# A change to a kernel

A Trainium2 kernel in raw Bass. Each change is traced through the code before it is run; then its result is given, and at the end why.

## The inputs

From the reference program:

~~~python
kernel_name = 'mk_seq_preln_d2_jaxref_r4_5b9f25'
~~~

The reference program's inputs, by name, type and shape:

~~~text
L0_attn_x: float32 [2, 2048, 256]
L0_attn_norm_w: float32 [256]
L0_attn_norm_b: float32 [256]
L0_attn_W_in: float32 [256, 1024]
L0_attn_conv_w: float32 [512, 1, 4]
L0_attn_conv_b: float32 [512]
L0_attn_W_x: float32 [512, 96]
L0_attn_W_dt: float32 [64, 512]
L0_attn_b_dt: float32 [512]
L0_attn_A_log: float32 [512, 16]
L0_attn_D: float32 [512]
L0_attn_W_out: float32 [512, 256]
L0_ffn_sim_matrix: float32 [256, 16]
L0_ffn_gates: float32 [16]
L0_ffn_q_proj: float32 [16, 256, 64]
L0_ffn_k_proj: float32 [16, 256, 64]
L0_ffn_v_proj: float32 [16, 256, 64]
L0_ffn_o_proj: float32 [16, 64, 256]
L1_attn_Wq: float32 [256, 256]
L1_attn_bq: float32 [256]
L1_attn_Wk: float32 [64, 256]
L1_attn_bk: float32 [64]
L1_attn_Wv: float32 [64, 256]
L1_attn_bv: float32 [64]
L1_attn_Wo: float32 [256, 256]
L1_attn_bo: float32 [256]
L1_ffn_q_proj_w: float32 [128, 256]
L1_ffn_router_w: float32 [48, 128]
L1_ffn_aux_keys: float32 [1024, 128]
L1_ffn_aux_values: float32 [1024, 256]
L1_ffn_reliability_mask: float32 [1024]
L1_ffn_unc_w1: float32 [64, 256]
L1_ffn_unc_b1: float32 [64]
L1_ffn_unc_w2: float32 [1, 64]
L1_ffn_unc_b2: float32 [1]
L1_ffn_gate_w1: float32 []
L1_ffn_gate_bias: float32 []
~~~

## The kernel

This version passes the check below. Parts that the changes do not touch are left out, as marked.

~~~python
import numpy as np
import concourse.bass as bass
from concourse import mybir
from contextlib import ExitStack
FP32 = mybir.dt.float32
BF16 = mybir.dt.bfloat16
ALU = mybir.AluOpType
ACT = mybir.ActivationFunctionType
AXIS_X = mybir.AxisListType.X
ds = bass.ds
B, L, D = 2, 2048, 256
T = B * L
TILE = 128
NT = T // TILE
CH = 512
TPC = CH // TILE
NCH = T // CH
# ... lines 18 to 22 left out
class Chain:
    def __init__(self, eng, sem, base=0):
        self.eng, self.sem, self.base, self.n = eng, sem, base, 0
# ... lines 26 to 28 left out
    def wait(self):
        self.eng.wait_ge(self.sem, self.base + self.n)
# ... lines 31 to 70 left out
NE, HD = 16, 64
# ... lines 72 to 99 left out
def mamba_front(nc, a, following):
# ... lines 101 to 108 left out
    with Scope(nc, "front") as s:
# ... lines 110 to 141 left out
        with nc.Block() as block:
# ... lines 143 to 314 left out
            def _(act):
                def move_in(c):
                    act.wait_ge(xnT_psum, c + 1)
                    at_least(act, z_psum, (c - 1) * NDI)
                    for k in range(KD):
                        nc.scalar.activation(xnT[:, c % 2, k, :], pT[:, k, :], ACT.Identity, bias=norm_b[:, k:k + 1], scale=norm_w[:, k:k + 1]).then_inc(xnT_ready, 1)
# ... lines 321 to 337 left out
                def softplus(c):
                    act.wait_ge(dt_read, (c + 1) * NDI)
                    nc.scalar.preload_act_table_set("natural_log_exp_and_others")
                    for m in range(NDI):
                        nc.scalar.activation(sp_log[:, m, :], sp_log[:, m, :], ACT.Exp, scale=-1.0).then_inc(exp_ready, 1)
                    for m in range(NDI):
                        act.wait_ge(exp_ready, c * NDI + m + 1)
                        nc.scalar.activation(sp_log[:, m, :], sp_log[:, m, :], ACT.Ln, bias=1.0).then_inc(log_ready, 1)
# ... lines 346 to 352 left out
                for c in range(NCH):
# ... lines 354 to 373 left out
                    for m in range(NDI):
                        act.wait_ge(dt_relu, c * NDI + m + 1)
                        nc.scalar.activation(sp_log[:, m, :], pXZ[:, at_dt(c, m) % RING, :], ACT.Abs, bias=b_dt[:, m:m + 1]).then_inc(dt_read, 1)
# ... lines 377 to 380 left out
                nc.scalar.activation(following.decay[:], following.decay[:], ACT.Copy, scale=-1.0).then_inc(following.decay_ready, 1)
# ... lines 382 to 453 left out
def selective_scan(nc, a, p, following):
# ... lines 455 to 462 left out
    with Scope(nc, "scan") as s:
# ... lines 464 to 483 left out
        with nc.Block() as block:
# ... lines 485 to 535 left out
            def _(act):
                def evacuate(i):
# ... lines 538 to 541 left out
                    nc.scalar.activation(hcT[:, i % NHC, :], hT[:, i % 2, :], ACT.Copy, scale=c_t[:, u * TPC + tile, n:n + 1]).then_inc(hc_ready, 1)
                act.wait_ge(decay_ready, 2)
                for k in range(LAST * NDI):
# ... lines 545 to 549 left out
                    nc.scalar.activation(abar[:, k % 2, :], delta[u % 2][:, m, :], ACT.Exp, scale=decay[:, m, n:n + 1]).then_inc(abar_ready, 1)
                    if k == 1:
                        for i in range(NDI):
                            nc.scalar.activation(diag[:, i, :], ident[:], ACT.Copy, scale=a_log[:, i, NS:NS + 1]).then_inc(diag_ready, 1)
# ... lines 554 to 672 left out
    ch = Chain(dve, p.ln_step, c * LN_STEPS + TPC)
# ... lines 674 to 724 left out
def expert_front(nc, a, p, following):
    with Scope(nc, "moe") as s:
# ... lines 727 to 732 left out
        ones, mhalf = s.sb("ones", [128, 128]), s.sb("mhalf", [128, NE])
# ... lines 734 to 747 left out
        pX = s.ps("pX", [128, CH])
# ... lines 749 to 753 left out
        const_set, simsq_ready, sim_psum, eps_ready, pow_sim, sim_ready, sig_ready = (s.sem(n) for n in (
            "const_set", "simsq_ready", "sim_psum", "eps_ready", "pow_sim", "sim_ready", "sig_ready"))
# ... lines 756 to 768 left out
        with nc.Block() as block:
# ... lines 770 to 812 left out
            def _(pool):
# ... lines 814 to 816 left out
                nc.gpsimd.memset(mhalf[:], -0.5).then_inc(const_set, 1)
                nc.gpsimd.memset(ones[:], 1.0).then_inc(const_set, 1)
                pool.wait_ge(const_set, 2)
# ... lines 820 to 827 left out
            def _(dve):
                def add_x(c, j0):
# ... lines 830 to 834 left out
                    for j in (j0, j0 + 1):
                        dve.wait_ge(x1_psum, c * TPC + j + 1)
                        nc.vector.tensor_tensor(x1[:, j, :], pX[:, (j % 2) * D:(j % 2 + 1) * D], xr[:, j, :], ALU.add).then_inc(x1_ready, 1)
# ... lines 838 to 865 left out
                def gate_a(c):
# ... lines 867 to 872 left out
                    for j in range(TPC):
                        nc.vector.scalar_tensor_tensor(logit[:, j, :], pX[:, j * NE:(j + 1) * NE], inv_norm[:, j:j + 1], gate_sig[:], ALU.mult, ALU.subtract).then_inc(lg_read, 1)
# ... lines 875 to 964 left out
            def _(act):
# ... lines 966 to 984 left out
                def move_rw(c):
                    act.wait_ge(rw_psum, c + 1)
                    at_least(act, rw_out, c * 16)
                    nc.scalar.activation(rwT[:], pX[0:TPC * NE, D:D + 128], ACT.Copy).then_inc(rwT_ready, 1)
                act.wait_ge(aux_in, 32)
                nc.scalar.activation(gate_sig[:], gate_sig[:], ACT.Sigmoid).then_inc(sig_ready, 1)
# ... lines 991 to 1003 left out
            def _(pe):
                def head_x(c, j0):
# ... lines 1006 to 1013 left out
                    for j in (j0, j0 + 1):
                        for m in range(NDI):
                            last = nc.tensor.matmul(pX[:, (j % 2) * D:(j % 2 + 1) * D], yT[:, m, j * 128:(j + 1) * 128], w_out[:, m, :], start=(m == 0), stop=(m == NDI - 1))
# ... lines 1017 to 1024 left out
                def logits(c):
                    pe.wait_ge(xT_ready, (c + 1) * KD)
                    pe.wait_ge(x1_ready, (c + 1) * TPC)
                    for j in range(TPC):
                        for k in range(KD):
                            last = nc.tensor.matmul(pX[:, j * NE:(j + 1) * NE], xT[:, c % 2, k, j * 128:(j + 1) * 128], sim[:, k, :], start=(k == 0), stop=(k == KD - 1))
# ... lines 1031 to 1044 left out
                def turn_rw(c):
                    pe.wait_ge(rw_ready, c + 1)
                    nc.tensor.transpose(pX[0:TPC * NE, D:D + 128], rw[:, c % 2, :, :].rearrange("p j e -> p (j e)"), ident[:]).then_inc(rw_psum, 1)
                pe.wait_ge(const_set, 2)
                pe.wait_ge(simsq_ready, 1)
                for k in range(KD):
                    last = nc.tensor.matmul(pQK[:, 0:NE], ones[:], sim_sq[:, k, :], start=(k == 0), stop=(k == KD - 1))
# ... lines 1052 to 1081 left out
def causal_attention(nc, a, p, following):
# ... lines 1083 to 1091 left out
    with Scope(nc, "causal") as s:
# ... lines 1093 to 1103 left out
        (s_psum, masked, max_ready, nmax_ready, exp_done, pT_psum, act_moved, dve_moved, attn_psum, rsum_ready, mix_ready, o_psum, x_ready) = (
            s.sem(n) for n in ("s_psum", "masked", "max_ready", "nmax_ready", "exp_done", "pT_psum", "act_moved", "dve_moved", "attn_psum",
# ... lines 1106 to 1113 left out
        with nc.Block() as block:
# ... lines 1115 to 1144 left out
            def _(dve):
                def peak(u):
                    qt = u % QT
                    dve.wait_ge(s_psum, u + 1)
# ... lines 1149 to 1192 left out
            def _(act):
                def exponent(u):
# ... lines 1195 to 1197 left out
                    nc.scalar.activation(probs[:, u % 2, 0:n], pS[:, 0:n], ACT.Exp, bias=nmax[:, u:u + 1], scale=SCALE, accum_out=ssum[:, u:u + 1]).then_inc(exp_done, 1)
# ... lines 1199 to 1212 left out
            def _(pe):
                def scores(u):
                    b, qt = divmod(u, QT)
                    if qt == 0:
                        pe.wait_ge(qk_in[b], 64)
                    at_least(pe, exp_done, u)
                    n = (qt + 1) * 128
                    for kc in range(GROUPS[u]):
                        k0, w, h = kc * CH, min(CH, n - kc * CH), kc % 2 * HD
                        last = nc.tensor.matmul(pS[:, k0:k0 + w], qT[h:h + HD, b, qt * 128:(qt + 1) * 128], kT[h:h + HD, b, kc // 2 * CH:kc // 2 * CH + w], start=True, stop=True)
                    last.then_inc(s_psum, 1)
# ... lines 1224 to 1252 left out
                scores(0)
                pe.wait_ge(ident_in, 16)
                for u in range(UNITS):
                    if u + 1 < UNITS:
                        scores(u + 1)
# ... lines 1258 to 1514 left out
BOT, RD, NK, TOP, UH = 128, 48, 1024, 8, 64
# ... lines 1516 to 1547 left out
def full_attention(nc, a, p, following):
# ... lines 1549 to 1576 left out
    with Scope(nc, "attn") as s:
# ... lines 1578 to 1606 left out
        with nc.Block() as block:
# ... lines 1608 to 1673 left out
            def _(act):
# ... lines 1675 to 1687 left out
                def body(bg, pair, par, first, last):
                    for qc in range(QC):
                        u = bg * QC + qc
                        start, end = first and qc == 0, last and qc == QC - 1
                        for kt in range(KT):
                            for item in step_items(kt):
                                if gone(item, start, end):
                                    continue
                                if item[0] == "e":
# ... lines 1697 to 1700 left out
                                    nc.scalar.activation(probs[:, kt % 4, h, :], pE[:, bank(item), :], ACT.Exp, scale=SCALE).then_inc(exp_done, 1)
# ... lines 1702 to 1843 left out
def key_lookup(nc, a, p):
    KV = NK // 128
    GONE = -3.0e38
    with Scope(nc, "look") as s:
        ident, w_o, b_o, w_q, w_r, keysT, values = p.ident, p.w_o, p.b_o, p.w_q, p.w_r, p.keysT, p.values
        w_u1, b_u1, w_u2, scalars, rk, ctx, x2 = p.w_u1, p.b_u1, p.w_u2, p.scalars, p.rk, p.ctx, p.x2
        ones, mhalf = s.sb("ones", [128, 128]), s.sb("mhalf", [128, TPC])
# ... lines 1851 to 1855 left out
        top, ntop = s.sb("top", [128, 2, TOP]), s.sb("ntop", [128, 2])
        top8, ntop8, e8, w8 = s.sb("top8", [128, 2, TOP]), s.sb("ntop8", [128, 2]), s.sb("e8", [128, 2, TOP]), s.sb("w8", [128, 2, TOP])
        sum8, inv8 = s.sb("sum8", [128, 2]), s.sb("inv8", [128, 2])
        slot = s.sb("slot", [128, 1])
        place = s.sb("place", [128, 2, TOP], mybir.dt.uint32)
        rows = s.sb("rows", [128, 2, TOP, D])
# ... lines 1862 to 1866 left out
        var_v, tmp_v, logv, gate = (s.sb(n, [128, NT]) for n in ("var_v", "tmp_v", "logv", "gate"))
# ... lines 1868 to 1871 left out
        pL, pX = s.ps("pL", [128, CH]), s.ps("pX", [128, CH])
        o_in, q_in, rest_in, c_in = p.o_in, p.q_in, p.rest_in, p.c_in
        dve_sem, const_set, biased, var_ready, rstd_ready = (s.sem(n) for n in ("dve_sem", "const_set", "biased", "var_ready", "rstd_ready"))
# ... lines 1875 to 1877 left out
        s_psum, ntop_ready, left_ready, exp_ready, weight_ready, look_psum, look_ready = (s.sem(n) for n in (
            "s_psum", "ntop_ready", "left_ready", "exp_ready", "weight_ready", "look_psum", "look_ready"))
        rk_psum, rk_moved, logv_ready, lsum_ready, lsum_psum, learn_ready, unc_ready, gate_ready, var_all = (s.sem(n) for n in (
            "rk_psum", "rk_moved", "logv_ready", "lsum_ready", "lsum_psum", "learn_ready", "unc_ready", "gate_ready", "var_all"))
# ... lines 1882 to 1884 left out
        rows_in = [s.sem(f"rows_in_{i}") for i in range(2)]
# ... lines 1886 to 1889 left out
        with nc.Block() as block:
            @block.sync
            def _(sp):
                sp.wait_ge(p.ctx_out, 16 * NCH * NKV)
                with sp.Fori(1, NCH) as c:
                    sp.wait_ge(x3_ready, c * TPC)
                    load_lookup_x(sp, a, p, c)
                for c in range(NCH):
                    sp.wait_ge(out_ready, (c + 1) * TPC)
                    sp.dma_start(out_view[:, c * TPC:(c + 1) * TPC, :], result[:, c % 4, :, :]).then_inc(out_done[c % 4], 16)
                for sem in out_done:
                    sp.wait_ge(sem, 16 * (NCH // 4))
            @block.gpsimd
            def _(pool):
                nc.gpsimd.memset(mhalf[:], -0.5).then_inc(const_set, 1)
                nc.gpsimd.memset(ones[:], 1.0).then_inc(const_set, 1)
                pool.wait_ge(const_set, 2)
                pool.wait_ge(o_in, 16 * O_LOADS)
                def bias(c):
                    pool.wait_ge(c_in, (c + 1) * 32)
                    nc.gpsimd.tensor_tensor(x2[:], x2[:], b_o[:].unsqueeze(1).broadcast_to([128, TPC, D]), ALU.add).then_inc(biased, 1)
                def root(c):
                    pool.wait_ge(var_ready, c + 1)
                    nc.gpsimd.tensor_tensor(rstd[:], var[:], mhalf[:], ALU.pow).then_inc(rstd_ready, 1)
                def keep(c):
                    pool.wait_ge(xh_ready, c + 1)
                    nc.gpsimd.tensor_tensor(sum_all[:, c * TPC:(c + 1) * TPC, :], x3[:], xh[:], ALU.add).then_inc(sum_kept, 1)
                def gather(o, first, end):
                    if first == 0:
                        pool.wait_ge(place_ready, o + 1)
                        at_least(pool, rows_summed, o - 1)
                    for k in range(first, end):
                        nc.gpsimd.indirect_dma_start(rows[:, o % 2, k, :], None, a["values"], bass.IndirectOffsetOnAxis(place[:, o % 2, k:k + 1], 0)).then_inc(rows_in[o % 2], 16)
                bias(0)
                root(0)
                bias(1)
                keep(0)
                for c in range(NCH):
                    gather(2 * c, 0, 3)
                    if c + 1 < NCH:
                        root(c + 1)
                    gather(2 * c, 3, TOP)
                    if c + 1 < NCH:
                        keep(c + 1)
                    if c + 2 < NCH:
                        bias(c + 2)
                    gather(2 * c + 1, 0, TOP)
            TILE_MARKS = 2
            STAT_MARKS = TPC + 7
            @block.vector
            def _(dve):
                def add(c, hlf):
                    if hlf == 0:
                        dve.wait_ge(biased, c + 1)
                        at_least(dve, sum_kept, c)
                    dve.wait_ge(x3_psum, c * 2 + hlf + 1)
                    for j in (2 * hlf, 2 * hlf + 1):
                        nc.vector.tensor_tensor(x3[:, j, :], pX[:, (j % 2) * D:(j % 2 + 1) * D], x2[:, j, :], ALU.add).then_inc(x3_ready, 1)
                def measure(c, base):
                    ch = Chain(dve, dve_sem, base)
                    dve.wait_ge(x3_ready, (c + 1) * TPC)
                    for j in range(TPC):
                        ch.mark(nc.vector.bn_stats(st[:, j, 0:6], x3[:, j, :]))
                    ch.wait()
                    me, mo, ve, vo = (st[:, :, k] for k in (1, 4, 2, 5))
                    mean, diff = st[:, :, 6], st[:, :, 7]
                    ch.mark(nc.vector.tensor_tensor(diff, me, mo, ALU.subtract))
                    ch.mark(nc.vector.tensor_tensor(mean, me, mo, ALU.add))
                    ch.step(nc.vector.tensor_tensor(var[:], ve, vo, ALU.add))
                    ch.mark(nc.vector.tensor_tensor(diff, diff, diff, ALU.mult))
                    ch.mark(nc.vector.tensor_scalar(mean, mean, 0.5, None, ALU.mult))
                    ch.step(nc.vector.tensor_scalar(var[:], var[:], 1.0 / D, None, ALU.mult))
                    ch.step(nc.vector.scalar_tensor_tensor(spread[:, ds(c * TPC, TPC)], diff, 0.25, var[:], ALU.mult, ALU.add))
                    nc.vector.tensor_scalar(var[:], spread[:, ds(c * TPC, TPC)], EPS, None, ALU.add).then_inc(var_ready, 1)
                    assert ch.n == STAT_MARKS
                def normalize(c):
                    dve.wait_ge(rstd_ready, c + 1)
                    at_least(dve, xh_psum, c)
                    for j in range(TPC):
                        ins = nc.vector.tensor_scalar(xh[:, j, :], x3[:, j, :], st[:, j, 6:7], rstd[:, j:j + 1], ALU.subtract, ALU.mult)
                    ins.then_inc(xh_ready, 1)
# ... lines 1971 to 1981 stand in the diff
                    nc.vector.match_replace(out=left[:, b, :], in_to_replace=top[:, b, :], in_values=pS[:, 0, :], imm_value=GONE).then_inc(left_ready, 1)
                    assert ch.n == TILE_MARKS
                def weigh(c, j):
                    o, b = 2 * c + j // 2, j // 2 % 2
                    dve.wait_ge(exp_ready, o + 1)
                    at_least(dve, wt_psum, o - 1)
                    nc.vector.scalar_tensor_tensor(weight[:, b, :], left[:, b, :], GONE, expd[:, b, :], ALU.is_equal, ALU.mult, accum_out=wsum[:, b:b + 1]).then_inc(weight_ready, 1)
# ... lines 1989 to 1997 stand in the diff
                    nc.vector.tensor_scalar(ntop8[:, b:b + 1], top8[:, b, 0:1], -1.0, None, ALU.mult).then_inc(ntop8_ready, 1)
                    nc.vector.max_index(place[:, b, :], top8[:, b, :], pS[:, 1, :]).then_inc(place_ready, 1)
                def weigh_rows(c, j):
                    o, b = 2 * c + j // 2, j // 2 % 2
                    dve.wait_ge(exp8_ready, o + 1)
                    nc.vector.reciprocal(inv8[:, b:b + 1], sum8[:, b:b + 1]).then_inc(inv8_ready, 1)
                    dve.wait_ge(inv8_ready, o + 1)
                    nc.vector.tensor_scalar(w8[:, b, :], e8[:, b, :], inv8[:, b:b + 1], None, ALU.mult).then_inc(w8_ready, 1)
                def sum_rows(c, j):
                    o, b = 2 * c + j // 2, j // 2 % 2
                    dve.wait_ge(prods_ready, o + 1)
                    nc.vector.tensor_tensor(rows[:, b, 0:4, :], rows[:, b, 0:4, :], rows[:, b, 4:8, :], ALU.add).then_inc(halved, 1)
                    dve.wait_ge(halved, 2 * o + 1)
                    nc.vector.tensor_tensor(rows[:, b, 0:2, :], rows[:, b, 0:2, :], rows[:, b, 2:4, :], ALU.add).then_inc(halved, 1)
                    dve.wait_ge(halved, 2 * o + 2)
                    nc.vector.tensor_tensor(look_all[:, ds(c * TPC + j, 1), :], rows[:, b, 0:1, :], rows[:, b, 1:2, :], ALU.add).then_inc(rows_summed, 1)
                def variances(ch):
                    ch.step(nc.vector.tensor_scalar(tmp_v[:], spread[:], EPS, None, ALU.add))
                    ch.step(nc.vector.reciprocal(tmp_v[:], tmp_v[:]))
                    nc.vector.tensor_tensor(var_v[:], spread[:], tmp_v[:], ALU.mult).then_inc(var_all, 1)
                def gate_input(ch):
                    dve.wait_ge(lsum_psum, 1)
                    ch.step(nc.vector.tensor_scalar(logsum[:], pX[:, 0:1], 1.0 / T, 1e-6, ALU.mult, ALU.add))
                    ch.step(nc.vector.reciprocal(logsum[:], logsum[:]))
                    ch.step(nc.vector.tensor_scalar(logv[:], logv[:], logsum[:, 0:1], 0.5, ALU.mult, ALU.mult))
                    dve.wait_ge(unc_ready, 1)
                    ch.step(nc.vector.scalar_tensor_tensor(gate[:], gate[:], 2.5, logv[:], ALU.mult, ALU.add))
                    nc.vector.tensor_scalar(gate[:], gate[:], 0.0, 5.0, ALU.max, ALU.min).then_inc(unc_ready, 1)
                def results(c):
                    dve.wait_ge(look_ready, (c + 1) * TPC // 2)
                    dve.wait_ge(rows_summed, (c + 1) * TPC // 2)
                    dve.wait_ge(sum_kept, c + 1)
                    if c >= 4:
                        dve.wait_ge(out_done[c % 4], 16)
                    for j in range(TPC):
                        n = c * TPC + j
                        nc.vector.scalar_tensor_tensor(result[:, c % 4, j, :], look_all[:, n, :], gate[:, n:n + 1], sum_all[:, n, :], ALU.mult, ALU.add).then_inc(out_ready, 1)
                dve.wait_ge(o_in, 16 * O_LOADS)
                nc.vector.tensor_tensor(rq_one[:], ident[:, RD:RD + 1], ident[:, HIGH + RD:HIGH + RD + 1], ALU.add).then_inc(one_set, 1)
                marks = 0
                add(0, 0)
                add(0, 1)
                measure(0, marks)
                marks += STAT_MARKS
                normalize(0)
                for i in range(2):
                    dve.wait_ge(rk_psum, i + 1)
                    nc.vector.tensor_copy(rk[HIGH * i:HIGH * i + RD, :], (pX, pL)[i][HIGH * i:HIGH * i + RD, :]).then_inc(rk_moved, 1)
                dve.wait_ge(qr_psum, 1)
                nc.vector.tensor_copy(w_qr[:], pL[:, 0:D].rearrange("p (k n) -> p k n", k=KD)).then_inc(qr_ready, 1)
                def body(c, first, ahead, base):
                    pick(c, 0, base)
                    base = base + TILE_MARKS
                    if ahead:
                        add(c + 1, 0)
                    place_top(c, 1)
                    learned(c)
                    if ahead:
                        add(c + 1, 1)
                        measure(c + 1, base)
                        base = base + STAT_MARKS
                    weigh(c, 0)
                    if ahead:
                        normalize(c + 1)
                    weigh_rows(c, 1)
                    if not first:
                        sum_rows(c - 1, 3)
                    pick(c, 2, base)
                    place_top(c, 3)
                    weigh(c, 2)
                    sum_rows(c, 1)
                    weigh_rows(c, 3)
                PER = STAT_MARKS + 2 * TILE_MARKS
                body(0, True, True, marks)
                marks += PER
                with dve.Fori(1, NCH - 1) as c:
                    body(c, False, True, marks + (c - 1) * PER)
                marks += (NCH - 2) * PER
# ... lines 2076 to 2097 stand in the diff
                sum_rows(last, 3)
                results(last)
            @block.scalar
            def _(act):
                def move(arrived, moved, n, dst):
                    act.wait_ge(arrived, n + 1)
                    for k in range(2):
                        ins = nc.scalar.activation(dst(k), pT[:, k, :], ACT.Copy)
                    ins.then_inc(moved, 1)
                def move_ctx(c):
                    move(ctx_psum, ctx_moved, c, lambda k: ctxT[:, k, :])
                def move_xh(c):
                    at_least(act, h1_psum, c)
                    move(xh_psum, xh_moved, c, lambda k: xT[:, k, :])
                def move_weights(o):
                    at_least(act, look_psum, o)
                    move(wt_psum, wt_moved, o, lambda k: weightT[:, 4 * k:4 * k + 4, :])
                def move_rq(c, par):
                    act.wait_ge(rq_psum, c + 1)
                    at_least(act, s_psum, (c - 1) * TPC)
                    nc.scalar.activation(rq[:, par, :], pX[:], ACT.Identity, bias=rq_one[:, 0:1], scale=float(RD) ** -0.5).then_inc(rq_ready, 1)
                def hidden(c):
                    act.wait_ge(h1_psum, c + 1)
                    at_least(act, learn_psum, c)
                    nc.scalar.activation(h1[:], pL[0:UH, :], ACT.Gelu, bias=b_u1[:, 0:1]).then_inc(h1_ready, 1)
                def expo(c, j):
                    o, b = 2 * c + j // 2, j // 2 % 2
                    act.wait_ge(ntop_ready, o + 1)
                    act.wait_ge(left_ready, o + 1)
                    at_least(act, weight_ready, o - 1)
                    nc.scalar.activation(expd[:, b, :], pS[:, 0, :], ACT.Exp, bias=ntop[:, b:b + 1]).then_inc(exp_ready, 1)
                def expo_rows(c, j):
                    o, b = 2 * c + j // 2, j // 2 % 2
                    act.wait_ge(ntop8_ready, o + 1)
                    nc.scalar.activation(e8[:, b, :], top8[:, b, :], ACT.Exp, bias=ntop8[:, b:b + 1], accum_out=sum8[:, b:b + 1]).then_inc(exp8_ready, 1)
                def scale_rows(c, j):
                    o, b = 2 * c + j // 2, j // 2 % 2
                    act.wait_ge(w8_ready, o + 1)
                    act.wait_ge(rows_in[b], (c + 1) * 16 * TOP)
                    for k in range(TOP):
                        ins = nc.scalar.activation(rows[:, b, k, :], rows[:, b, k, :], ACT.Copy, scale=w8[:, b, k:k + 1])
                    ins.then_inc(prods_ready, 1)
                def finish(c, j):
                    o, b = 2 * c + j // 2, j // 2 % 2
                    act.wait_ge(winv_ready, o + 1)
                    act.wait_ge(look_psum, o + 1)
                    nc.scalar.activation(look_all[:, ds(c * TPC + j, 1), :], pL[:, 0:D], ACT.Copy, scale=winv[:, b:b + 1]).then_inc(look_ready, 1)
                move_ctx(0)
                move_xh(0)
                act.wait_ge(one_set, 1)
                move_rq(0, 0)
                move_ctx(1)
                act.wait_ge(rest_in, 16 * REST_LOADS)
                hidden(0)
                def body(c, first, ahead, npar):
                    expo(c, 0)
                    expo_rows(c, 1)
                    if not first:
                        scale_rows(c - 1, 3)
                        finish(c - 1, 2)
                    if ahead:
                        move_xh(c + 1)
                    move_weights(2 * c)
                    if ahead:
                        move_rq(c + 1, npar)
                    expo(c, 2)
                    if ahead == 2:
                        move_ctx(c + 2)
                    scale_rows(c, 1)
                    expo_rows(c, 3)
                    finish(c, 0)
                    if ahead:
                        hidden(c + 1)
                    move_weights(2 * c + 1)
                body(0, True, 2, 1)
                with act.Fori(0, NCH // 2 - 2) as pair:
                    for par in range(2):
                        body(pair * 2 + 1 + par, False, 2, par)
                body(NCH - 3, False, 2, 0)
                body(NCH - 2, False, 1, 1)
                last = NCH - 1
                act.wait_ge(var_all, 1)
# ... lines 2180 to 2194 stand in the diff
                finish(last, 2)
                scale_rows(last, 3)
            @block.tensor
            def _(pe):
                def flip(src, arrived):
                    for i in range(8):
                        last = nc.tensor.transpose(pT[:, i // 4, (i % 4) * 128:(i % 4 + 1) * 128], src(i // 4, i % 4), ident[:])
                    last.then_inc(arrived, 1)
                def flip_ctx(c):
                    pe.wait_ge(c_in, (c + 1) * 32)
                    flip(lambda k, j: ctx[:, j, k * 128:(k + 1) * 128], ctx_psum)
                def flip_xh(c):
                    pe.wait_ge(xh_ready, c + 1)
                    flip(lambda k, j: xh[:, j, k * 128:(k + 1) * 128], xh_psum)
                def flip_weights(c, j):
                    o, b = 2 * c + j // 2, j // 2 % 2
                    pe.wait_ge(weight_ready, o + 1)
                    flip(lambda k, i: weight[:, b, (4 * k + i) * 128:(4 * k + i + 1) * 128], wt_psum)
                def x3_pair(c, hlf):
                    if hlf == 0:
                        pe.wait_ge(ctx_moved, c + 1)
                    else:
                        pe.wait_ge(x3_ready, c * TPC + 2)
                    for j in (2 * hlf, 2 * hlf + 1):
                        for k in range(KD):
                            last = nc.tensor.matmul(pX[:, (j % 2) * D:(j % 2 + 1) * D], ctxT[:, k, j * 128:(j + 1) * 128], w_o[:, k, :], start=(k == 0), stop=(k == KD - 1))
                    last.then_inc(x3_psum, 1)
                def project(c):
                    pe.wait_ge(xh_moved, c + 1)
                    pe.wait_ge(x3_ready, (c + 1) * TPC)
                    for k in range(KD):
                        last = nc.tensor.matmul(pX[:], w_qr[:, k, :], xT[:, k, :], start=(k == 0), stop=(k == KD - 1))
                    last.then_inc(rq_psum, 1)
                def widen(c):
                    at_least(pe, look_ready, 2 * c - 1)
                    for k in range(KD):
                        last = nc.tensor.matmul(pL[0:UH, :], w_u1[:, k, :], xT[:, k, :], start=(k == 0), stop=(k == KD - 1))
                    last.then_inc(h1_psum, 1)
                def learn(c):
                    pe.wait_ge(h1_ready, c + 1)
                    for j in range(TPC):
                        last = nc.tensor.matmul(pL[:, j:j + 1], h1[:, j * 128:(j + 1) * 128], w_u2[:], start=True, stop=True)
                    last.then_inc(learn_psum, 1)
                def scores(c, j, cpar):
                    o, b = 2 * c + j // 2, j % 2
                    if b:
                        at_least(pe, place_ready, o)
                    else:
                        at_least(pe, exp_ready, o)
                        at_least(pe, left_ready, o)
                    for i in range(NK // CH):
                        last = nc.tensor.matmul(pS[:, b, i * CH:(i + 1) * CH], rq[HIGH * i:HIGH * i + RD + 1, cpar, j * 128:(j + 1) * 128], rk[HIGH * i:HIGH * i + RD + 1, :], start=True, stop=True)
                    last.then_inc(s_psum, 1)
                def lookup(c, j):
                    o = 2 * c + j // 2
                    pe.wait_ge(wt_moved, o + 1)
                    at_least(pe, look_ready, o)
                    if j == 2:
                        pe.wait_ge(learn_ready, min(c + 2, NCH) if isinstance(c, int) else c + 2)
                    for k in range(KV):
                        last = nc.tensor.matmul(pL[:, 0:D], weightT[:, k, :], values[:, k, :], start=(k == 0), stop=(k == KV - 1))
                    last.then_inc(look_psum, 1)
                pe.wait_ge(o_in, 16 * O_LOADS)
                flip_ctx(0)
                x3_pair(0, 0)
                x3_pair(0, 1)
                pe.wait_ge(x3_ready, TPC)
                pe.wait_ge(q_in, 16 * Q_LOADS)
                for i in range(2):
                    nc.tensor.matmul((pX, pL)[i][:], w_r[:], keysT[:, i * CH:(i + 1) * CH], start=True, stop=True).then_inc(rk_psum, 1)
                flip_xh(0)
                pe.wait_ge(rk_moved, 2)
                for k in range(KD):
                    last = nc.tensor.matmul(pL[:, k * 128:(k + 1) * 128], w_q[:, k * 128:(k + 1) * 128], w_r[:], start=True, stop=True)
                last.then_inc(qr_psum, 1)
                pe.wait_ge(qr_ready, 1)
                project(0)
                pe.wait_ge(xh_moved, 1)
                flip_ctx(1)
                pe.wait_ge(rq_ready, 1)
                scores(0, 0, 0)
                x3_pair(1, 0)
                scores(0, 1, 0)
                pe.wait_ge(rest_in, 16 * REST_LOADS)
                widen(0)
                learn(0)
# ... lines 2281 to 2287 stand in the diff
                        scores(c, 3, cpar)
                        at_least(pe, wt_moved, 2 * c)
                        if first:
                            pe.wait_ge(ctx_moved, 2)
                        flip_xh(c + 1)
                        pe.wait_ge(xh_moved, c + 2)
                    else:
                        pe.wait_ge(wt_moved, 2 * c)
                    flip_weights(c, 0)
# ... lines 2297 to 2306 stand in the diff
                    lookup(c, 0)
                    if ahead:
                        pe.wait_ge(rq_ready, c + 2)
                        scores(c + 1, 0, 1 - cpar)
                    if ahead == 2:
                        x3_pair(c + 2, 0)
                    if ahead:
                        widen(c + 1)
                        scores(c + 1, 1, 1 - cpar)
                    if ahead == 2:
                        pe.wait_ge(ctx_moved, c + 3)
                    else:
                        pe.wait_ge(wt_moved, 2 * c + 1)
                    flip_weights(c, 2)
                    if ahead:
                        learn(c + 1)
                    else:
                        lookup(c, 2)
                body(0, True, 2, 0)
                with pe.Fori(0, NCH // 2 - 2) as pair:
                    for par in range(2):
                        body(pair * 2 + 1 + par, False, 2, 1 - par)
                body(NCH - 3, False, 2, 1)
                body(NCH - 2, False, 1, 0)
                body(NCH - 1, False, 0, 1)
        s.clear(p)
def build_program(nc, inputs, out):
    a = dict(inputs)
    a["out"] = out
    for name, shape, dt in (("xr", (T, D), FP32), ("uT", (DI, T), FP32), ("gT", (DI, T), FP32), ("dT", (DI, T), FP32),
                            ("BC", (2 * NS, T), FP32), ("yT", (DI, T), FP32),
                            ("x1", (T, D), FP32), ("rwT", (T // TILE * NE, TILE), FP32), ("qkT", (2 * HD, T), FP32), ("v0", (T, HD), FP32),
                            ("x2", (T, D), FP32), ("q_parts", (3, D, T), BF16), ("k_parts", (3, KVD, T), BF16), ("v1", (T, KVD), FP32),
                            ("ctx", (T, D), FP32)):
        a[name] = nc.dram_tensor(f"mid_{name}", shape, dt, kind="Internal").ap()
    with expert_ahead(nc) as expert:
        with scan_ahead(nc) as scan:
            mamba_front(nc, a, scan)
            selective_scan(nc, a, scan, expert)
        with lookup_ahead(nc) as look:
            with rotary_ahead(nc) as rotary:
                with causal_ahead(nc) as causal:
                    expert_front(nc, a, expert, causal)
                    causal_attention(nc, a, causal, rotary)
                with attention_ahead(nc) as attention:
                    rotary_front(nc, a, rotary, attention)
                    full_attention(nc, a, attention, look)
            key_lookup(nc, a, look)
def columns(v, parts=128):
    v = np.asarray(v)
    return np.ascontiguousarray(np.swapaxes(v.reshape((-1, parts) + v.shape[1:]), 0, 1))
def lay_out(i):
    g = {k.replace('L0_attn_', 'm_').replace('L0_ffn_', 'e_').replace('L1_attn_', 'h_').replace('L1_ffn_', 'f_'): np.ascontiguousarray(np.asarray(v)) for k, v in i.items()}
    a = {'x': g['m_x'].reshape(-1, 256), 'ident': np.eye(128, dtype=np.float32)}
    a['W_in'], a['W_x'], a['W_dt'], a['W_out'] = g['m_W_in'], g['m_W_x'], g['m_W_dt'], g['m_W_out']
    for n in ('norm_w', 'norm_b', 'conv_b', 'b_dt', 'A_log', 'D'):
        a[n] = columns(g['m_' + n])
    a['conv_w'] = columns(g['m_conv_w'].reshape(512, 4))
    a['a_log_d'] = np.ascontiguousarray(np.concatenate([columns(g['m_A_log']), columns(g['m_D'])[:, :, None]], axis=2))
    a['sim'] = g['e_sim_matrix']
    a['gates'] = g['e_gates'].reshape(1, 16)
    a['expert_no'] = np.tile(np.arange(16, dtype=np.float32), (128, 1))
    qkv = np.concatenate([g['e_q_proj'], g['e_k_proj'], g['e_v_proj']], axis=2)
    a['w_qkv'] = np.ascontiguousarray(qkv.transpose(1, 0, 2).reshape(256, -1))
    a['w_o'] = g['e_o_proj'].reshape(1024, 256)
    a['above'] = np.triu(np.full((128, 128), -1e30, np.float32), 1)
    place = np.arange(16)
    partner = np.where(place < 8, 2 * place + 1, 2 * (place - 8))
    rows = lambda n: (np.arange(n) // 16) * 16 + partner[np.arange(n) % 16]
    w = [g['h_Wq'], g['h_Wk'], g['h_Wq'][rows(256)], g['h_Wk'][rows(64)]]
    a['w_qk'] = np.ascontiguousarray(np.concatenate(w, axis=0).T)
    a['w_v'] = np.ascontiguousarray(g['h_Wv'].T)
    a['b_v'] = g['h_bv'].reshape(1, 64)
    b_qk = np.zeros((128, 6), np.float32)
    for i, v in enumerate((g['h_bq'][:128], g['h_bq'][128:], g['h_bk'], g['h_bq'][rows(256)][:128], g['h_bq'][rows(256)][128:], g['h_bk'][rows(64)])):
        b_qk[:len(v), i] = v
    a['b_qk'] = b_qk
    freq = (1.0 / np.float32(10000.0) ** (np.arange(0, 16, 2, dtype=np.float32) / np.float32(16))).astype(np.float32)
    turn = (np.arange(2048, dtype=np.float32)[None, :] * freq[np.arange(128) % 8][:, None]).astype(np.float32)
    a['cos'] = np.cos(turn).astype(np.float32)
# ... lines 2387 to 2395 left out
def kernel(**inputs):
# ... lines 2397 to 2404 left out
    return r.results[0]["out_0"].reshape(B, L, D)
~~~

## The check

Each version is built for the chip and then run in the instruction-level simulator with its race detector on. The run must end, and the outputs must be finite and agree with the reference within bounds. A version can fail by a data race, a semaphore race, a deadlock, NaN or inf, wrong values, a read of memory that it has not written, or a refusal by the build. The simulator fills memory that was never written with NaN and refuses most reads of bytes that still belong to an earlier tile. The race detector takes semaphore waits and drains, with what follows from them, as order. Queue order serves between TensorE's matmuls and transposes, except in the row-tile case below; on another engine it does not order a compute instruction's write after an earlier compute instruction's read, whatever the distance. It also counts as data races, when nothing orders them, two engines on one PSUM bank and 32-partition quadrant, reads included; two matmuls from different row tiles of one tiling mode into one bank and quadrant; and two Pool instructions in which different Q7 cores both read or both write the same 16 partitions, the cores being counted from each operand's start partition. A wait on an engine's compute instruction covers its earlier compute instructions. Most reads of SBUF or PSUM bytes last written under another tensor's name are refused, padding included.

## Change 1, to the kernel above

~~~diff
--- before.py
+++ after.py
@@ -1971,11 +1971,11 @@
                 def learned(c):
                     dve.wait_ge(learn_psum, c + 1)
                     nc.vector.tensor_scalar(learned_all[:, ds(c * TPC, TPC)], pL[:, 0:TPC], 1.0, None, ALU.mult).then_inc(learn_ready, 1)
-                def pick(c, j, base):
+                def pick(c, j, base, order=None):
                     o, b = 2 * c + j // 2, j // 2 % 2
                     ch = Chain(dve, dve_sem, base)
                     at_least(dve, weight_ready, o)
-                    dve.wait_ge(s_psum, c * TPC + j + 1)
+                    dve.wait_ge(s_psum, c * TPC + (j if order is None else order) + 1)
                     ch.mark(nc.vector.memset(wsum[:, b:b + 1], 0.0))
                     ch.step(nc.vector.max(top[:, b, :], pS[:, 0, :]))
                     nc.vector.tensor_scalar(ntop[:, b:b + 1], top[:, b, 0:1], -1.0, None, ALU.mult).then_inc(ntop_ready, 1)
@@ -1989,9 +1989,9 @@
                     dve.wait_ge(weight_ready, o + 1)
                     at_least(dve, look_ready, o - 1)
                     nc.vector.reciprocal(winv[:, b:b + 1], wsum[:, b:b + 1]).then_inc(winv_ready, 1)
-                def place_top(c, j):
+                def place_top(c, j, order=None):
                     o, b = 2 * c + j // 2, j // 2 % 2
-                    dve.wait_ge(s_psum, c * TPC + j + 1)
+                    dve.wait_ge(s_psum, c * TPC + (j if order is None else order) + 1)
                     nc.vector.memset(slot[:], 0.0).then_inc(slot_ready, 1)
                     nc.vector.max(top8[:, b, :], pS[:, 1, :]).then_inc(top8_ready, 1)
                     dve.wait_ge(top8_ready, o + 1)
@@ -2076,22 +2076,25 @@
                 last = NCH - 1
                 ch = Chain(dve, dve_sem, marks)
                 variances(ch)
+                place_top(last, 1)
                 pick(last, 0, marks + ch.n)
                 ch.n += TILE_MARKS
                 learned(last)
-                place_top(last, 1)
+                gate_input(ch)
+                dve.wait_ge(rows_in[1], last * 16 * TOP)
+                place_top(last, 3, order=2)
                 weigh(last, 0)
                 weigh_rows(last, 1)
                 sum_rows(last - 1, 3)
-                gate_input(ch)
-                pick(last, 2, marks + ch.n)
-                ch.n += TILE_MARKS
-                place_top(last, 3)
-                weigh(last, 2)
                 weigh_rows(last, 3)
                 dve.wait_ge(gate_ready, 1)
-                for c in range(NCH // 2):
+                results(0)
+                pick(last, 2, marks + ch.n, order=3)
+                ch.n += TILE_MARKS
+                for c in range(1, 3):
                     results(c)
+                weigh(last, 2)
+                results(3)
                 sum_rows(last, 1)
                 for c in range(NCH // 2, NCH - 1):
                     results(c)
@@ -2180,15 +2183,15 @@
                 nc.scalar.activation(logv[:], var_v[:], ACT.Ln, bias=1.0, accum_out=tmp_v[:, 0:1]).then_inc(lsum_ready, 1)
                 act.wait_ge(learn_ready, NCH)
                 nc.scalar.activation(gate[:], learned_all[:], ACT.Sigmoid, bias=scalars[:, 0:1]).then_inc(unc_ready, 1)
+                act.wait_ge(unc_ready, 2)
+                nc.scalar.activation(gate[:], gate[:], ACT.Sigmoid, bias=scalars[:, 2:3], scale=scalars[:, 1:2]).then_inc(gate_ready, 1)
                 expo(last, 0)
                 expo_rows(last, 1)
+                expo_rows(last, 3)
                 scale_rows(last - 1, 3)
                 finish(last - 1, 2)
                 move_weights(2 * last)
-                act.wait_ge(unc_ready, 2)
-                nc.scalar.activation(gate[:], gate[:], ACT.Sigmoid, bias=scalars[:, 2:3], scale=scalars[:, 1:2]).then_inc(gate_ready, 1)
                 expo(last, 2)
-                expo_rows(last, 3)
                 scale_rows(last, 1)
                 finish(last, 0)
                 move_weights(2 * last + 1)
@@ -2281,7 +2284,12 @@
                 def body(c, first, ahead, cpar):
                     if ahead:
                         x3_pair(c + 1, 1)
-                    scores(c, 2, cpar)
+                        scores(c, 2, cpar)
+                    else:
+                        pe.wait_ge(const_set, 2)
+                        pe.wait_ge(lsum_ready, 1)
+                        nc.tensor.matmul(pX[:, 0:1], ones[:], tmp_v[:, 0:1], start=True, stop=True).then_inc(lsum_psum, 1)
+                        scores(c, 3, cpar)
                     if not first:
                         lookup(c - 1, 2)
                     if ahead:
@@ -2297,10 +2305,7 @@
                     if ahead:
                         project(c + 1)
                     else:
-                        pe.wait_ge(const_set, 2)
-                        pe.wait_ge(lsum_ready, 1)
-                        nc.tensor.matmul(pX[:, 0:1], ones[:], tmp_v[:, 0:1], start=True, stop=True).then_inc(lsum_psum, 1)
-                        scores(c, 3, cpar)
+                        scores(c, 2, cpar)
                     if ahead == 2:
                         pe.wait_ge(wt_moved, 2 * c + 1)
                         flip_ctx(c + 2)
~~~

### Trace

1. The hunks, with NCH = 8, TPC = 4, last = 7.
- Hunk 1: `pick` takes `order`; it alters the value waited for on `s_psum`.
- Hunk 2: the same for `place_top`.
- Hunk 3 (vector tail): `place_top(last, 1)` goes ahead of `pick(last, 0)`. `gate_input` and `place_top(last, 3, order=2)` move up, with a new wait `rows_in[1] >= last*16*TOP`. `pick(last, 2, order=3)` goes behind `results(0)`, `weigh(last, 2)` behind `results(2)`. It touches, among others, top8, ntop8, place, slot, pS, wsum, gate, result and dve_sem.
- Hunk 4 (scalar tail): the second gate Sigmoid and `expo_rows(last, 3)` move up (gate, e8, sum8).
- Hunk 5 (tensor, ahead = 0): the pX matmul and `scores(c, 3)` go ahead of `lookup(c-1, 2)`.
- Hunk 6: `scores(c, 2)` takes the later place.

2. Do the `s_psum` values match the new order? Body 6 issues scores(7,0) and scores(7,1), counts 29 and 30. Body 7 issues scores(7,3), count 31, then scores(7,2), count 32. `place_top(7,3,order=2)` waits for 28+2+1 = 31, `pick(7,2,order=3)` for 32, `place_top(7,1)` for 30, `pick(7,0)` for 29. All four name the right matmuls. In body 0 to 6 `order` is None, so for example `pick(3,2)` still waits for 15.

3. Overwrites of pS. scores(7,3) has b = 1, o = 15 and waits for `place_ready` 15, which is `max_index` of place_top(7,1), the last reader of pS[:,1]. scores(7,2) has b = 0 and waits for `exp_ready` 15 and `left_ready` 15: expo(7,0) and the match_replace of pick(7,0). Both halves are released before they are written. Banks of the i = 0 and i = 1 row tiles stay distinct (`i * CH`).

4. The pX matmul now comes earlier. Its bank was last written by project(7) and read by move_rq(7); body 6 holds `pe.wait_ge(rq_ready, c + 2)` = 8. Its input tmp_v[:,0:1] is ordered by `lsum_ready` 1 and ones by `const_set` 2, both waits having moved with the matmul. No later instruction writes pX.

5. pL: learn(7) writes columns 0 to 3, learned(7) reads them. lookup(6,2) has o = 13, waits for `wt_moved` 14, `look_ready` 13 and `learn_ready` min(8,8) = 8. So the columns are read before the lookup overwrites them.

6. place_top(7,1), o = 14, b = 0. Does anything still read top8[:,0], ntop8[:,0] or place[:,0]? expo_rows(6,1) was waited for by weigh_rows(6,1) (`exp8_ready` 13). The gathers of o = 12 ended before scale_rows(6,1), through `rows_in[0]` 896, and sum_rows(6,1) waited for `prods_ready` 13. The DVE's own reads in place_top(6,1) lie behind later completion waits such as `halved`. Closed.

7. place_top(7,3), o = 15, b = 1, now precedes sum_rows(6,3), which used to prove that the gathers of o = 13 had read place[:,1]. The added wait is for 7*16*8 = 896. Odd o = 1, 3, ..., 13 gives 7 gathers of 8 DMAs at 16 each, exactly 896. Could gather(15) supply part of that count? It waits for `place_ready` 16, issued after this wait, so no. The Trainium skill's page "DMA: Bandwidth & Descriptors" warns that two in-flight DMAs sharing a semaphore can fill each other's count; here 896 is the full sum of everything issued. top8[:,1] and ntop8[:,1] were released by `exp8_ready` 14 in weigh_rows(6,3). The slot memset follows the `top8_ready` 15 wait, which covers the earlier memset.

8. scale_rows(6,3) on ScalarE also waits for `rows_in[1]` 896, now after place_top(7,3) may have let Pool go on. Can gather(15) overwrite rows[:,1] first? `at_least(pool, rows_summed, o - 1)` demands 14. The sums come in the order o = 0, 1, ..., so 14 means sum_rows(6,3) is complete, and that one waited for `prods_ready` 14. The gather is held back.

9. The early expo_rows(7,3) writes e8[:,1] and sum8[:,1]. Readers: weigh_rows(6,3) on DVE, before place_top(7,3). The wait `ntop8_ready` 16 is on a later DVE instruction and so covers them. w8[:,1] is rewritten by weigh_rows(7,3) only after sum_rows(6,3), hence after scale_rows(6,3) read it. `exp8_ready` is incremented 15 then 16 in order, and weigh_rows(7,1), (7,3) wait for those.

10. Chain counts on dve_sem: variances makes ch.n = 2; pick(7,0) has base marks+2 and adds 2, giving 4; gate_input has four steps, 8; pick(7,2) has base marks+8. place_top, weigh and results leave dve_sem alone. The sums agree with issue order.

11. Is there a cycle? DVE place_top(7,1) needs `s_psum` 30. PE before it needs `look_ready` 13 in widen(7), finish(6,0), which precedes the ACT tail. ACT then waits for `var_all`, given by variances ahead of place_top(7,1). Ln releases the PE matmul; learned(7) releases the first Sigmoid; gate_input has `lsum_psum` 1 and `unc_ready` 1, and makes `unc_ready` 2. ACT runs the gate, then expo(7,0) (pick(7,0) is earlier on DVE), expo_rows(7,1), expo_rows(7,3). The last needs place_top(7,3), which needs scores(7,3) (`place_ready` 15) and gather(13) (`place_ready` 14, `rows_summed` 12). Neither depends on scale_rows(6,3).

12. Further on: weigh(7,0) has `exp_ready` 15 and `look_ready` 13. sum_rows(6,3) needs scale_rows(6,3), whose `w8_ready` 14 came from body 6. PE does lookup(6,2), flip_weights(7,0) (`weight_ready` 15), scores(7,2), so pick(7,2) gets 32. ACT does finish(6,2), move_weights(14), expo(7,2). weigh(7,2) waits for `exp_ready` 16 and, before winv[:,1], `look_ready` 14, which is finish(6,2). sum_rows(7,1) gets `prods_ready` 15 from gather(14) (`place_ready` 15, `rows_summed` 13). Nothing circular appears.

13. Results: 0, then 1 and 2, then 3, then 4 to 6, then 7; each once and in order, as `out_ready` (c+1)*4 on SP expects. results(0) follows `gate_ready` 1 and has `look_ready` 2, `rows_summed` 2. results(4) waits for out_done[0] 16. wsum[:,1], cleared in pick(7,2), was last read by the reciprocal of weigh(6,2), covered by the `halved` waits since.

14. The moved weight_ready counts: weigh(7,0) gives 15, pick(7,2) waits for 15, weigh(7,2) gives 16. No new name, space or operand form arises. The bodies of `at_least` and `Chain.step` are left out; their use is unchanged.

15. Weighing: no fault found. The riskiest new access is the write of place[:,1] ahead of sum_rows(6,3), closed by `dve.wait_ge(rows_in[1], last * 16 * TOP)`. The version is expected to pass.

Verdict before the run: it passes the check (chance of passing: 93 in 100).

### Result

The version passed the check.

## Why change 1 passed

A near version deadlocked:

~~~text
DeadlockException: Deadlock detected!
simulate(): machine quiescent with 27 timeline(s) still parked — deadlock:
  core 0 I-43189: parked on SemWait { wait: SyncWait { sync_type: semaphore, id: 134, ant_name: Some("look_out_ready"), wait_mode: sem_ge_imm, wait_value: Some(4), wait_reg: None }, receive_overhead_ns: 0 }
  core 0 I-43651: parked on SemWait { wait: SyncWait { sync_type: semaphore, id: 139, ant_name: Some("look_place_ready"), wait_mode: sem_ge_imm, wait_value: Some(16), wait_reg: None }, receive_overhead_ns: 8 }
[cut]
~~~

From that version to this one:

~~~diff
--- before.py
+++ after.py
@@ -1972,9 +1972,9 @@
                     dve.wait_ge(learn_psum, c + 1)
                     nc.vector.tensor_scalar(learned_all[:, ds(c * TPC, TPC)], pL[:, 0:TPC], 1.0, None, ALU.mult).then_inc(learn_ready, 1)
-                def pick(c, j, base):
+                def pick(c, j, base, order=None):
                     o, b = 2 * c + j // 2, j // 2 % 2
                     ch = Chain(dve, dve_sem, base)
                     at_least(dve, weight_ready, o)
-                    dve.wait_ge(s_psum, c * TPC + j + 1)
+                    dve.wait_ge(s_psum, c * TPC + (j if order is None else order) + 1)
                     ch.mark(nc.vector.memset(wsum[:, b:b + 1], 0.0))
                     ch.step(nc.vector.max(top[:, b, :], pS[:, 0, :]))
@@ -1990,7 +1990,7 @@
                     at_least(dve, look_ready, o - 1)
                     nc.vector.reciprocal(winv[:, b:b + 1], wsum[:, b:b + 1]).then_inc(winv_ready, 1)
-                def place_top(c, j):
+                def place_top(c, j, order=None):
                     o, b = 2 * c + j // 2, j // 2 % 2
-                    dve.wait_ge(s_psum, c * TPC + j + 1)
+                    dve.wait_ge(s_psum, c * TPC + (j if order is None else order) + 1)
                     nc.vector.memset(slot[:], 0.0).then_inc(slot_ready, 1)
                     nc.vector.max(top8[:, b, :], pS[:, 1, :]).then_inc(top8_ready, 1)
@@ -2083,5 +2083,5 @@
                 gate_input(ch)
                 dve.wait_ge(rows_in[1], last * 16 * TOP)
-                place_top(last, 3)
+                place_top(last, 3, order=2)
                 weigh(last, 0)
                 weigh_rows(last, 1)
@@ -2090,5 +2090,5 @@
                 dve.wait_ge(gate_ready, 1)
                 results(0)
-                pick(last, 2, marks + ch.n)
+                pick(last, 2, marks + ch.n, order=3)
                 ch.n += TILE_MARKS
                 for c in range(1, 3):
~~~

The place most easily broken is the swapped score order in the last tile group. Body 7 on TensorE now issues `scores(c, 3, cpar)` as `s_psum` 31 and `scores(c, 2, cpar)` as 32. The first sits ahead of `flip_weights(c, 0)`, the second behind it. `place_top(last, 3, order=2)` waits for 28+2+1 = 31, the matmul that fills pS[:,1].

In the near version `place_top(last, 3)` waited for 32. VectorE would stand there, ahead of `weigh(last, 0)`. TensorE needs `weight_ready` 15 for flip_weights(7,0), and only weigh(7,0) gives it. So scores(7,2) never issues and 32 never comes. The message fits: the wait for `look_place_ready` 16 is likely Pool's gather of o = 15, fed by the `max_index` of that place_top. The wait for `look_out_ready` 4 is likely the sync engine waiting on results(0), also behind it. The VectorE and TensorE waits themselves are not in the uncut part.

The deciding rule comes from the code: an engine's queue is in order, so a wait on a count must not name a matmul that depends on that engine's own later work. The other early move, place[:,1] rewritten before sum_rows(6,3), is held by `dve.wait_ge(rows_in[1], last * 16 * TOP)`, 7·16·8 = 896; a version without it is not run.

On a chip. No chip run of this version is shown, and a pass in the simulator leaves that open.

The trace in hindsight. The forecast was right. Step 2 decided it: it recounted `s_psum` as 31 for scores(7,3) and 32 for scores(7,2) and matched both `order` values. Steps 11 and 12 then followed the chain from place_top(7,3) through weigh(7,0) to flip_weights(7,0) with `weight_ready` 15, and the pass settles the question of a cycle there. Step 7's 896 recounts correctly. Steps 3, 5, 8, 11, 12 and 14 use waits made through the left-out body of `at_least`, and step 10 on that of `Chain.step`.

To carry over. When producers that share one counting semaphore are reordered, recompute each consumer's count from the new issue order. Then check that the instruction reaching that count does not depend on work queued behind the waiting engine.
